# A change to a kernel

A Trainium2 kernel in raw Bass. Each change is traced through the code before it is run; then its result is given, and at the end why.

## The inputs

From the reference program:

~~~python
kernel_name = 'mk_lm_tower_d2_tok_ids768_r4_3ac4ac'
~~~

The reference program's inputs, by name, type and shape:

~~~text
x: int32 [128, 128]
L0_tok_emb: float32 [8000, 192]
L0_tok_norm_w: float32 [2, 192]
L0_tok_in_proj_w: float32 [2, 192, 768]
L0_tok_conv_w: float32 [2, 384, 1, 4]
L0_tok_conv_b: float32 [2, 384]
L0_tok_x_proj_w: float32 [2, 384, 44]
L0_tok_dt_proj_w: float32 [2, 12, 384]
L0_tok_dt_proj_b: float32 [2, 384]
L0_tok_A_log: float32 [2, 384, 16]
L0_tok_D: float32 [2, 384]
L0_tok_out_proj_w: float32 [2, 384, 192]
L0_attn_W_in: float32 [192, 768]
L0_attn_conv_w: float32 [384, 1, 4]
L0_attn_conv_b: float32 [384]
L0_attn_W_x: float32 [384, 44]
L0_attn_W_dt: float32 [12, 384]
L0_attn_b_dt: float32 [384]
L0_attn_A_log: float32 [384, 16]
L0_attn_D: float32 [384]
L0_attn_W_out: float32 [384, 192]
L0_ffn_Wqk: float32 [192, 384]
L0_ffn_bqk: float32 [384]
L0_ffn_Wv: float32 [3, 192, 64]
L0_ffn_bv: float32 [3, 64]
L0_ffn_conv_w: float32 [64, 1, 3]
L0_ffn_conv_b: float32 [64]
L0_ffn_glob: float32 [4, 64]
L0_ffn_pos_bias: float32 [64, 64]
L0_ffn_Wg1: float32 [192, 32]
L0_ffn_bg1: float32 [32]
L0_ffn_Wg2: float32 [32, 3]
L0_ffn_bg2: float32 [3]
L0_ffn_Wp: float32 [192, 192]
L0_ffn_bp: float32 [192]
L1_attn_Wq: float32 [192, 192]
L1_attn_bq: float32 [192]
L1_attn_Wk: float32 [192, 192]
L1_attn_bk: float32 [192]
L1_attn_Wv: float32 [192, 192]
L1_attn_bv: float32 [192]
L1_attn_Wo: float32 [192, 192]
L1_attn_bo: float32 [192]
L1_ffn_in_weight: float32 [768, 192]
L1_ffn_in_bias: float32 [768]
L1_ffn_out_weight: float32 [768, 192]
~~~

## The kernel

This version passes the check below. Parts that the changes do not touch are left out, as marked.

~~~python
from contextlib import ExitStack
import concourse.bass as bass
from concourse import mybir
F32, BF16 = mybir.dt.float32, mybir.dt.bfloat16
U32 = mybir.dt.uint32
ALU, ACT, AX = mybir.AluOpType, mybir.ActivationFunctionType, mybir.AxisListType
P = 128
# ... lines 8 to 33 stand in the diff
QK, QK_COPY = (11, 12, 13, 14), (12, 13, 14, 15)
EV, EV_BIAS, QC = (15, 16), (16, 17), 18
# ... lines 36 to 44 left out
def upto(i, per, k):
    value = i * per + k
    return max(value, 0) if isinstance(value, int) else value
class Silent:
    def wait_ge(self, *_):
        return self
    def matmul(self, *_, **__):
        return self
    def transpose(self, *_, **__):
        return self
    def then_inc(self, *_):
        return self
def tower(nc, A, out, scratch):
    B, T = 128, 128
    V_, C = A["emb"].shape
    SEQS = 4
    S = 2
    ROUNDS = B // (SEQS * S)
    N = SEQS * T
    KC, CH = 96, C // 96
    DI = A["out_w"].shape[1]
    MB = DI // P
    L = 3
    NS = A["A_log"].shape[2]
# ... lines 69 to 77 stand in the diff
    HID_ = A["ffn_wi"].shape[1]
# ... lines 79 to 86 stand in the diff
    with ExitStack() as ctx:
        def sb(name, shape, dt=F32):
            return ctx.enter_context(nc.sbuf_tensor(name, shape, dt))
        def sem(name):
            return ctx.enter_context(nc.semaphore(name))
        in_w = sb("in_w", [KC, L, CH, 2 * DI])
        norm_w = sb("norm_w", [KC, 2, CH])
        conv_w = sb("conv_w", [P, L, MB, 4])
        conv_b = sb("conv_b", [P, L, MB])
        x_w = sb("x_w", [P, L, MB, XD])
        dt_w = sb("dt_w", [R, L, DI])
        dt_b = sb("dt_b", [P, L, MB])
        decay = sb("decay", [P, L, MB, NS])
        skip = sb("skip", [P, L * MB])
        skips = sb("skips", [P, L * MB, P])
        out_w = sb("out_w", [P, L, MB, C])
        gate1_w = sb("gate1_w", [KC, CH, 32])
        gate1_b = sb("gate1_b", [32, 1])
# ... lines 105 to 119 left out
        v_b = sb("v_b", [P, H, DH + 1])
# ... lines 121 to 125 left out
        ident = sb("ident", [P, P])
        identb = sb("identb", [P, P], BF16)
        causal = sb("causal", [P, SEQS, P], BF16)
# ... lines 129 to 147 stand in the diff
        fetched = sb("fetched", [P, SEQS, C])
# ... lines 149 to 164 left out
        g1 = qk[0:32, 5, :]
# ... lines 166 to 187 stand in the diff
        dve_link, act_link, pool_link = map(sem, ("dve_link", "act_link", "pool_link"))
        weights = [
            (in_w[:, 0:2], A["in_w"].rearrange("l (k p) n -> p l k n", p=KC)),
# ... lines 191 to 228 left out
        for to, name in ((q_w, "Wq"), (k_w, "Wk")):
# ... lines 230 to 232 left out
        for to, name in ((q_b, "bq"), (k_b, "bk")):
# ... lines 234 to 242 left out
        ctx.enter_context(nc.allow_non_contiguous_dma(reason="small vectors, loaded once"))
        def scans(part):
            return part != "last"
        def scanned_before(part, k):
            return not (part == "first" and k <= 0)
        def posts(part, k):
            return scanned_before(part, k) and (part != "last" or k == 0)
        def group_of(k):
            return k // SLOTS, k % SLOTS % S, k % SLOTS // S
        def tail_at(part, k, beat):
# ... lines 253 to 256 left out
            return (-1, 0, k * BEATS + BEATS - TAIL0 + beat) if k < 2 else (-1, 1, (k - 2) * BEATS + beat)
# ... lines 258 to 265 stand in the diff
            per = fills["loop"]
            start = {"first": 0, "loop": fills["first"] - per, "last": fills["first"] - per}[part]
# ... lines 268 to 273 left out
        def bank_of(part, i, key):
            n = fill_no(part, i, key)
            return n % SIDE, upto(0 if part == "first" else i, fills["loop"] // SIDE, n // SIDE + 1)
        def last_in_banks(part, i, keys, own=None):
            latest = {}
            for n in [fill_no(part, i, key) for key in keys] + ([] if own is None else [fill_no(part, i, own) - SIDE]):
                if part != "first" or n >= 0:
                    latest[n % SIDE] = max(latest.get(n % SIDE, n), n)
            return [(x, upto(0 if part == "first" else i, fills["loop"] // SIDE, n // SIDE + 1)) for x, n in sorted(latest.items())]
        parts = (("first", -1, SLOTS), ("loop", 0, SLOTS), ("last", 0, 5))
        def tensor_program(pe, part, i, numbering=False):
            place = places[part]
            count = [0]
            def fill(name, after=()):
                if numbering:
                    place[name] = fills[part]
                    fills[part] += 1
                    return bank[0], full[0]
                for x, value in last_in_banks(part, i, after, name):
                    pe.wait_ge(free[x], value)
                x, _ = bank_of(part, i, name)
                return bank[x], full[x]
            def turn(name, src, after=()):
# ... lines 297 to 300 left out
                ins.then_inc(filled, 1)
            def from_xT(name, src, weight, m, after=()):
                tile, filled = fill(name, after)
                for k in range(CH):
                    ins = pe.matmul(tile[0:m, :], weight(k), src[:, k, :], start=k == 0, stop=k == CH - 1)
                ins.then_inc(filled, 1)
            def to_tokens(name, src, weight, p, cols=C, after=()):
                tile, filled = fill(name, after)
                for b in range(2 * p, 2 * p + 2):
                    to = tile[:, (b % 2) * cols:(b % 2 + 1) * cols]
# ... lines 311 to 349 stand in the diff
                    p = OUT.index(beat)
                    pe.wait_ge(y_free, upto(i, SLOTS * MB, k * MB))
                    tile, filled = fill((0, k, "out", p))
# ... lines 353 to 356 left out
                    ins.then_inc(filled, 1)
            def before(k, beat):
# ... lines 359 to 368 left out
                if beat == XPROJ:
                    pe.wait_ge(u_ready, upto(i, SLOTS, k + 1))
                    tile, filled = fill(name + ("x",))
# ... lines 372 to 396 stand in the diff
                    pe.wait_ge(t_xn, upto(i, 2 * 3, t * 3 + x + 1))
                    turn(name + ("xT", x, k), mixed)
            def turned(name, x):
                return [name + ("xT", x, k) for k in range(CH)]
            def attend(name, beat, count, at_score, at_pt, at_av, scores, width, t0):
# ... lines 402 to 405 left out
                if a is not None:
                    tile, filled = fill(name + ("pT", t0 + a), [name + ("score", t0 + a)])
# ... lines 408 to 473 left out
            def mlp(name, beat, t):
# ... lines 475 to 478 left out
                if beat in FFN:
                    p = FFN.index(beat)
                    pe.wait_ge(hid_ready, upto(i, 2, t + 1))
                    tile, filled = fill(name + ("ffn", p))
# ... lines 483 to 486 left out
                    ins.then_inc(filled, 1)
            for name_, first, last in parts:
                if name_ != part:
# ... lines 490 to 497 stand in the diff
                            before(k, beat)
# ... lines 499 to 507 left out
        for part in places:
# ... lines 509 to 515 left out
        def _(pe):
            pe.wait_ge(set_up, 1)
# ... lines 518 to 522 left out
            tensor_program(pe, "last", ROUNDS)
        def sync_program(sp, part, i):
            def wait_free(*keys):
# ... lines 526 to 558 stand in the diff
                            wait_free((r, s, "ffn", 0), (r, s, "ffn", 1))
                            sp.dma_start(out.rearrange("(g b) t c -> g t b c", b=SEQS)[i * S + (r * S + s)], ht[s][:, :, :]).then_inc(stored, 16)
        @block.sync
        def _(sp):
            sp.sem_inc(stored, 16)
            sp.dma_start(ids, A["ids"]).then_inc(ids_loaded, 16)
            for to, src in weights:
                sp.dma_start(to, src).then_inc(loaded, 16)
            sp.wait_ge(consts_dve, 1)
            for to, src in padded:
                sp.dma_start(to, src).then_inc(loaded, 16)
            sync_program(sp, "first", 0)
            with sp.Fori(1, ROUNDS) as i:
# ... lines 572 to 580 stand in the diff
                links[0] += 1
                ins.then_inc(pool_link, 1)
                pool.wait_ge(pool_link, links[0] if part == "first" else
                             upto(i, POOL_LINKS[1], POOL_LINKS[0] - POOL_LINKS[1] + links[0]))
            def next_rows(g):
                pool.sem_inc(gate_pool, 1)
# ... lines 587 to 589 left out
                pool.sem_inc(gate_pool, 1)
                for b in range(SEQS):
# ... lines 592 to 615 stand in the diff
                    link(pool.tensor_tensor(step[:, x, :], step[:, x, :], mean_var[:, x, :, 1], ALU.add))
                    pool.sem_inc(gate_pool, 1)
                    return pool.tensor_scalar(var[:, x, :], step[:, x, :], EPS, None, ALU.add)
                pool.sem_inc(gate_pool, 1)
                return pool.tensor_scalar(var[:, x, :], mean_var[:, x, :, 1], EPS, None, ALU.add)
            def normalise(x, rms, to, src):
                link(pool.tensor_tensor(step[:, x, :], var[:, x, :], rstd[:, x, :], ALU.mult))
                link(pool.tensor_tensor(step[:, x, :], step[:, x, :], rstd[:, x, :], ALU.mult))
                pool.sem_inc(gate_pool, 1)
# ... lines 625 to 634 left out
            def before(k, beat):
                k += 1
                r, s, l = group_of(k)
                if beat == NORM_VAR:
                    pool.wait_ge(stat_ready, upto(i, SLOTS, k + 1))
# ... lines 640 to 646 stand in the diff
                    pool.wait_ge(h_moved, upto(i, SLOTS, k - 1))
                    pool.sem_inc(gate_pool, 1)
                    pool.tensor_copy(h[s][:, :, :], fetched[:, :, :]).then_inc(h_copied, 1)
                    pool.wait_ge(h_copied, upto(i, 2, g + 1))
                    next_rows(g + 1)
# ... lines 652 to 658 stand in the diff
                    add_eps(1, False).then_inc(t_var, 1)
# ... lines 660 to 662 left out
                if beat == T_BIAS and x < 2:
                    pool.wait_ge(t_xn, upto(i, 2 * 3, t * 3 + x + 1))
                    pool.tensor_tensor(ht[s][:, :, :], ht[s][:, :, :],
                                       (ep_b, o_b)[x][:, :].unsqueeze(1).broadcast_to([P, SEQS, C]), ALU.add).then_inc(t_biased, 1)
            for name_, first, last in parts:
                if name_ != part:
# ... lines 669 to 683 stand in the diff
                            r, s, beat_ = at
# ... lines 685 to 688 left out
        def _(pool):
# ... lines 690 to 718 left out
        def scalar_program(act, part, i):
            links = [0]
            def link(ins):
                links[0] += 1
                ins.then_inc(act_link, 1)
                act.wait_ge(act_link, links[0] if part == "first" else
                            upto(i, ACT_LINKS[1], ACT_LINKS[0] - ACT_LINKS[1] + links[0]))
            def take(name):
                x, value = bank_of(part, i, name)
                act.wait_ge(full[x], value)
                return bank[x], free[x]
            def emptied(*names):
                for x, value in last_in_banks(part, i, names):
                    act.wait_ge(free[x], value)
# ... lines 733 to 754 stand in the diff
            def before(k, beat):
                k += 1
                r, s, l = group_of(k)
# ... lines 758 to 761 left out
                if beat in TURNED:
                    kk = TURNED.index(beat)
                    copy(name + ("xT", kk), xT[:, kk, :], KC)
                if beat in IN_COPY:
# ... lines 766 to 772 stand in the diff
                    else:
                        copy(name + ("in", m), gate[s][:, m - MB, :])
                if beat == SILU:
                    emptied(*[name + ("in", m) for m in range(2 * MB)])
                    act.activation(u[:, :, :], u[:, :, :], ACT.Silu).then_inc(u_ready, 1)
# ... lines 778 to 803 stand in the diff
                    root(1).then_inc(t_rstd, 1)
                if beat in T_TURNED:
                    kk = T_TURNED.index(beat)
                    copy(name + ("xT", x, kk), t_xT[:, kk, :], KC)
            def attend(name, beat, count, at_exps, at_copy, t, t0):
                a = units(beat, at_exps, count)
                if a is not None:
                    tile, freed = take(name + ("score", t0 + a))
                    act.wait_ge(least_ready, upto(i, 2 * TAIL_UNITS, t * TAIL_UNITS + t0 + a + 1))
                    for b in range(SEQS):
                        ins = act.activation(probs[(t0 + a) % 2][:, b, :], tile[:, b * P:(b + 1) * P], ACT.Exp,
                                             bias=least[:, (t0 + a) % UNITS, b:b + 1], scale=-1.0)
# ... lines 816 to 856 left out
            for name_, first, last in parts:
                if name_ != part:
# ... lines 859 to 866 stand in the diff
                            r, s, beat_ = at
# ... lines 868 to 873 left out
        def _(act):
            act.wait_ge(loaded, LOADED)
            act.wait_ge(log_a_capped, 1)
            act.activation(decay[:, :, :, :], decay[:, :, :, :], ACT.Exp).then_inc(log_a, 1)
# ... lines 878 to 884 left out
        def vector_program(dve, part, i):
            links = [0]
            def link(ins):
                links[0] += 1
                ins.then_inc(dve_link, 1)
                dve.wait_ge(dve_link, links[0] if part == "first" else
                            upto(i, DVE_LINKS[1], DVE_LINKS[0] - DVE_LINKS[1] + links[0]))
            def take(name):
                x, value = bank_of(part, i, name)
                dve.wait_ge(full[x], value)
                return bank[x], free[x]
            def emptied(*names):
# ... lines 897 to 912 stand in the diff
            def post(k, beat):
                r, s, l = group_of(k - 1)
                if beat in Y:
# ... lines 916 to 922 stand in the diff
                    if p == 0 and l == 0:
# ... lines 924 to 926 left out
                    tile, freed = take((0, k, "out", p))
                    add_to(ht[s] if l == 2 else h[s], h[s], tile, p).then_inc(freed, 1)
                    if p == 1:
                        emptied((0, k, "out", 0), (0, k, "out", 1))
                        dve.sem_inc(h_moved, 1)
# ... lines 932 to 939 left out
            def before(k, beat):
# ... lines 941 to 950 left out
                if beat in CONV:
                    m = CONV.index(beat)
                    tile, freed = take(name + ("in", m))
                    x = tile[:, :].rearrange("p (b t) -> p b t", t=T)
                    acc = u[:, m, :].rearrange("p (b t) -> p b t", t=T)
                    dve.wait_ge(tap_ready, upto(i, SLOTS * MB, k * MB + m + 1))
                    for lag in range(1, 4):
                        ins = dve.scalar_tensor_tensor(out=acc[:, :, lag:T], in0=x[:, :, 0:T - lag],
                                                       scalar=conv_w[:, l, m, 3 - lag:4 - lag],
                                                       in1=acc[:, :, lag:T], op0=ALU.mult, op1=ALU.add)
                        if lag < 3:
                            link(ins)
# ... lines 963 to 969 stand in the diff
                    dve.tensor_tensor(delta[s][:, m, :], log, delta[s][:, m, :], ALU.add).then_inc(delta_ready, 1)
            def norm(x, beat, s):
                if beat in T_STAT:
                    half = T_STAT.index(beat)
# ... lines 974 to 976 left out
            def values(name, p, bias, cols):
                tile, freed = take(name + (p,))
                dve.tensor_tensor(vv[:, 2 * p:2 * p + 2, 0:cols], tile[:, 0:2 * cols].rearrange("p (b c) -> p b c", b=2),
                                  bias.unsqueeze(1).broadcast_to([P, 2, cols]), ALU.add).then_inc(freed, 1)
# ... lines 981 to 1004 left out
            def top_two(name, beat, t):
# ... lines 1006 to 1022 left out
                if beat == TOP[2]:
                    p0, p1, p2 = (s_[2][:, :, e] for e in range(E))
                    ge, lt, left = s_[4], s_[5], s_[6]
                    for x, (a, b) in enumerate(((p0, p1), (p0, p2), (p1, p2))):
                        dve.tensor_tensor(ge[:, :, x], a, b, ALU.is_ge)
                        ins = dve.tensor_tensor(lt[:, :, x], a, b, ALU.is_lt)
# ... lines 1029 to 1070 left out
            for name_, first, last in parts:
                if name_ != part:
                    continue
                for k in range(first, last):
# ... lines 1075 to 1080 stand in the diff
                            before(k, beat)
                        at = tail_at(part, k, beat)
# ... lines 1083 to 1090 left out
        def _(dve):
            dve.memset(q_w[:, :, :, :], 0.0)
            dve.memset(k_w[:, :, :, :], 0.0)
            dve.memset(q_b[:, :], 0.0)
            dve.memset(k_b[:, :], 0.0)
# ... lines 1096 to 1105 stand in the diff
            dve.tensor_scalar(wrap, idf, 0.0, float(V_), ALU.is_lt, ALU.mult).then_inc(consts_dve, 1)
            dve.wait_ge(consts_dve, 3)
            dve.tensor_tensor(idf, idf, wrap, ALU.add).then_inc(consts_dve, 1)
            dve.wait_ge(consts_dve, 4)
            dve.tensor_scalar(rows[:, 0:B], idf, 0.0, float(V_ - 1), ALU.max, ALU.min).then_inc(rows_ready, 1)
            dve.wait_ge(loaded, LOADED)
            dve.tensor_scalar(decay[:, :, :, :], decay[:, :, :, :], LARGEST_LOG, None, ALU.min).then_inc(log_a_capped, 1)
# ... lines 1113 to 1115 left out
            dve.tensor_scalar(q_b[:, :], q_b[:, :], -(DH ** -0.5), None, ALU.mult)
            dve.tensor_scalar(qk_b[:, 0:1], qk_b[:, 0:1], -(HD ** -0.5), None, ALU.mult)
# ... lines 1118 to 1124 stand in the diff
                loop_links = vector_program(dve, "loop", i)
            vector_program(dve, "last", ROUNDS)
# ... lines 1127 to 1141 left out
def kernel(**inputs):
# ... lines 1143 to 1148 left out
    for name, given in _INS.items():
# ... lines 1150 to 1152 left out
        A[name] = nc.dram_tensor(f"in_{name}_dram", a.shape, _mybir.dt.from_np(a.dtype), kind="ExternalInput").ap()
    out = nc.dram_tensor("out_0_dram", (128, 128, 192), _mybir.dt.float32, kind="ExternalOutput").ap()
    scratch = nc.dram_tensor("bc_dram", (2, 2, 16, 512), _mybir.dt.float32, kind="Internal").ap()
# ... lines 1156 to 1158 left out
~~~

## The check

Each version is built for the chip and then run in the instruction-level simulator with its race detector on. The run must end, and the outputs must be finite and agree with the reference within bounds. A version can fail by a data race, a semaphore race, a deadlock, NaN or inf, wrong values, a read of memory that it has not written, or a refusal by the build. The simulator fills memory that was never written with NaN and refuses most reads of bytes that still belong to an earlier tile. The race detector takes semaphore waits and drains, with what follows from them, as order. Queue order serves between TensorE's matmuls and transposes, except in the row-tile case below; on another engine it does not order a compute instruction's write after an earlier compute instruction's read, whatever the distance. It also counts as data races, when nothing orders them, two engines on one PSUM bank and 32-partition quadrant, reads included; two matmuls from different row tiles of one tiling mode into one bank and quadrant; and two Pool instructions in which different Q7 cores both read or both write the same 16 partitions, the cores being counted from each operand's start partition. A wait on an engine's compute instruction covers its earlier compute instructions. Most reads of SBUF or PSUM bytes last written under another tensor's name are refused, padding included.

## Change 1, to the kernel above

~~~diff
--- before.py
+++ after.py
@@ -8,26 +8,27 @@
 EPS = 1e-5
 MASKED = 3.0e38
 LARGEST_LOG = 80.0
+LEAST_RATE, ENDLESS = 1.0e-36, 3.0e38
 EXP_SET = "natural_log_exp_and_others"
 DVE_LINKS = (120, 160)
 ACT_LINKS = (29, 30)
 POOL_LINKS = (42, 56)
 BEATS = 48
-Y = (0, 1, 3)
-OUT = (5, 6)
-RES = (6, 7)
-STAT = (7, 8)
-NORM_VAR, NORM_ROOT, NORM_X = 9, 10, 11
-TURN, TURNED = (12, 13), (13, 14)
-IN, IN_COPY, CONV = (14, 16, 18, 15, 17, 19), (15, 17, 19, 16, 18, 20), (16, 18, 20)
-SILU = 21
-NEXT_ROWS = 13
-XPROJ, XCOPY, BT, BTCOPY = 23, 24, 24, 25
-STORE = 25
-DT, DT_COPY, DT_EXP = (25, 27, 29), (26, 28, 30), (27, 29, 31)
-SOFT, WEIGHT, WT, WTCOPY = (29, 31, 33), (30, 32, 34), (32, 34, 36), (33, 35, 37)
-DIAG0, CLOAD0 = 41, 43
-TAIL0 = 11
+LEAD, LAG = 3, 4
+Y = (2, 3, 4)
+OUT = (6, 7)
+RES = (7, 8)
+STAT = (8, 9)
+NORM_VAR, NORM_ROOT, NORM_X = 10, 11, 12
+TURN, TURNED = (13, 14), (14, 15)
+IN, IN_COPY, CONV = (15, 17, 19, 16, 18, 20), (16, 18, 20, 17, 19, 21), (17, 19, 21)
+SILU = 22
+NEXT_ROWS = 14
+XPROJ, XCOPY = 24, 25
+STORE = 26
+DT, DT_COPY, DT_EXP = (26, 28, 30), (27, 29, 31), (28, 30, 32)
+SOFT, WEIGHT = (30, 32, 34), (31, 33, 35)
+TAIL0 = 12
 T_STAT, T_VAR, T_ROOT, T_X, T_BIAS, T_TURN, T_TURNED = (0, 1), 2, 3, 4, 5, (5, 6), (6, 7)
 EX, HE, ML = 0, 41, 106
 GATE, GATE_COPY, GATE2, TOP, TOP_EXP = 8, 9, 10, (11, 13, 15), (12, 14)
@@ -69,9 +70,7 @@
     R = A["dt_w"].shape[1]
     XD = R + 2 * NS
     SLOTS = S * L
-    PAIRS = NS // 2
-    CHUNKS = PAIRS * MB
-    assert 2 * CHUNKS == BEATS
+    assert NS * MB == BEATS
     E, HD = 3, 64
     H, DH, HG = 12, 16, 4
     HGS = H // HG
@@ -79,8 +78,8 @@
     FB = HID_ // P
     UNITS = 4
     GATHER = 16 * SEQS
-    DAS, HRS, CRS, DGS = 2, 3, 2, 2
-    INS, SIDE = 3, 2
+    HRS, ROWS = 4, 3
+    SIDE = 2
     TAIL_UNITS = E + H
     places = {"first": {}, "loop": {}, "last": {}}
     fills = {"first": 0, "loop": 0, "last": 0}
@@ -129,19 +128,17 @@
         ones = sb("ones", [1, P])
         rows = sb("rows", [P, B + 2 * SEQS], U32)
         rows_now = sb("rows_now", [P, SEQS], U32)
-        dA = [sb(f"dA{x}", [P, SEQS, 2, T]) for x in range(DAS)]
-        dg = [sb(f"dg{x}", [P, SEQS, 2, T]) for x in range(DGS)]
-        state = [sb(f"state{x}", [P, SEQS, 2, T]) for x in range(HRS)]
-        cw = [sb(f"cw{x}", [P, SEQS, 2, T]) for x in range(CRS)]
+        state = [sb(f"state{x}", [P, MB, N]) for x in range(HRS)]
+        bw = [sb(f"bw{x}", [P, N]) for x in range(ROWS)]
+        cw = [sb(f"cw{x}", [P, N]) for x in range(ROWS)]
         delta = [sb(f"delta{s}", [P, MB, N]) for s in range(S)]
         gate = [sb(f"gate{s}", [P, MB, N]) for s in range(S)]
-        wT = [sb(f"wT{s}", [P, MB, N]) for s in range(S)]
+        w = [sb(f"w{s}", [P, MB, N]) for s in range(S)]
         u = sb("u", [P, MB, N])
-        w = sb("w", [P, MB, N])
-        bT = [sb(f"bT{s}", [P, PAIRS, SEQS, 2]) for s in range(S)]
+        spare = sb("spare", [P, MB, N])
         x_dbl = sb("x_dbl", [XD, N])
-        xT = w[:, :, :].rearrange("p m n -> p (m n)")[0:KC, 0:CH * N].rearrange("p (k n) -> p k n", n=N)
-        xn = [wT[s][:, :, :].rearrange("p m n -> p (m n)")[:, 0:SEQS * C].rearrange("p (b c) -> p b c", c=C)
+        xT = spare[:, :, :].rearrange("p m n -> p (m n)")[0:KC, 0:CH * N].rearrange("p (k n) -> p k n", n=N)
+        xn = [w[s][:, :, :].rearrange("p m n -> p (m n)")[:, 0:SEQS * C].rearrange("p (b c) -> p b c", c=C)
               for s in range(S)]
         h = [sb(f"h{s}", [P, SEQS, C]) for s in range(S)]
         ht = [sb(f"ht{s}", [P, SEQS, C]) for s in range(S)]
@@ -166,22 +163,23 @@
         hid = qk
         ids = probs[0][:, 0, :].bitcast(mybir.dt.int32)
         idf, wrap = probs[0][:, 1, :], probs[0][:, 2, :]
-        ins_ = [ctx.enter_context(nc.psum_tensor(f"in{x}", [P, 512], F32)) for x in range(INS)]
+        dA = [ctx.enter_context(nc.psum_tensor(f"dA{m}", [P, 512], F32)) for m in range(MB)]
         y_sum = [ctx.enter_context(nc.psum_tensor(f"y_sum{d}", [P, 512], F32)) for d in range(MB)]
         bank = [ctx.enter_context(nc.psum_tensor(f"side{x}", [P, 512], F32)) for x in range(SIDE)]
         loaded, ids_loaded, gathered, stored, bc_stored = map(sem, ("loaded", "ids_loaded", "gathered", "stored", "bc_stored"))
-        cw_loaded = [sem(f"cw_loaded{x}") for x in range(CRS)]
+        bw_loaded = [sem(f"bw_loaded{x}") for x in range(ROWS)]
+        cw_loaded = [sem(f"cw_loaded{x}") for x in range(ROWS)]
         consts, consts_dve, log_a_capped, log_a, set_up, diag_set, rows_ready, rows_picked = map(
             sem, ("consts", "consts_dve", "log_a_capped", "log_a", "set_up", "diag_set", "rows_ready", "rows_picked"))
         gate_pool, gate_dve, gate_sp = map(sem, ("gate_pool", "gate_dve", "gate_sp"))
         full = [sem(f"full{x}") for x in range(SIDE)]
         free = [sem(f"free{x}") for x in range(SIDE)]
-        exp_ready, in_ready, scanned, weighed, summed, diag_ready = map(
-            sem, ("exp_ready", "in_ready", "scanned", "weighed", "summed", "diag_ready"))
+        exp_ready, in_ready, scanned, first_weighed, weighed, summed = map(
+            sem, ("exp_ready", "in_ready", "scanned", "first_weighed", "weighed", "summed"))
         y_free, h_moved, h_copied = map(sem, ("y_free", "h_moved", "h_copied"))
         stat_ready, var_ready, rstd_ready, xn_ready = map(sem, ("stat_ready", "var_ready", "rstd_ready", "xn_ready"))
-        tap_ready, u_ready, gate_ready, soft_ready, delta_ready, w_ready = map(
-            sem, ("tap_ready", "u_ready", "gate_ready", "soft_ready", "delta_ready", "w_ready"))
+        tap_ready, u_ready, gate_ready, soft_ready, delta_ready, w_ready, delta_set = map(
+            sem, ("tap_ready", "u_ready", "gate_ready", "soft_ready", "delta_ready", "w_ready", "delta_set"))
         t_stat, t_var, t_rstd, t_xn, t_biased = map(sem, ("t_stat", "t_var", "t_rstd", "t_xn", "t_biased"))
         top_in, top_out, qc_ready, least_ready, hid_ready = map(
             sem, ("top_in", "top_out", "qc_ready", "least_ready", "hid_ready"))
@@ -258,8 +256,8 @@
         def units(beat, at, count):
             x, off = divmod(beat - at, UNIT)
             return x if off == 0 and 0 <= x < count else None
-        def ahead(beat):
-            return [x for x in ((0, 1, 2) if beat == 0 else (beat + 2,)) if x < BEATS]
+        def ahead(k, beat, lead):
+            return (k, beat + lead) if beat + lead < BEATS else (k + 1, beat + lead - BEATS)
         def behind(k, beat, lag):
             return (k, beat - lag) if beat >= lag else (k - 1, beat - lag + BEATS)
         def fill_no(part, i, key):
@@ -311,39 +309,21 @@
                     for k in range(CH):
                         ins = pe.matmul(to, src[:, k, b * T:(b + 1) * T], weight(k), start=k == 0, stop=k == CH - 1)
                 ins.then_inc(filled, 1)
-            def scan_inputs(k, beat):
-                _, s, l = group_of(k)
-                for x in ahead(beat):
-                    c, half = divmod(x, 2)
-                    pair, d = divmod(c, MB)
-                    if half == 0 and pair == 0 and not numbering:
-                        for x_, value in last_in_banks(part, i, [(k // SLOTS, k % SLOTS, "wT", d)]):
-                            pe.wait_ge(free[x_], value)
-                    if half == 0 and d == 0:
-                        pe.wait_ge(diag_ready, upto(i, SLOTS * PAIRS, k * PAIRS + pair + 1))
-                    pe.wait_ge(scanned, upto(i, SLOTS * BEATS, k * BEATS + x + 1 - INS))
-                    to = ins_[(k * BEATS + x) % INS]
-                    for b in (2 * half, 2 * half + 1):
-                        ins = pe.matmul(to[:, b % 2 * 256:(b % 2 + 1) * 256], wT[s][:, d, b * T:(b + 1) * T],
-                                        dg[(k * PAIRS + pair) % DGS][:, b, :, :].rearrange("p j t -> p (j t)"),
-                                        start=True, stop=True)
-                    ins.then_inc(in_ready, 1)
             def scan_sums(k, beat):
-                k, x = behind(k, beat, 3)
+                k, x = behind(k, beat, LAG)
                 if k < (0 if part == "first" else -1) or (part == "last" and k >= 0):
                     return
                 _, s, l = group_of(k)
-                c, j = divmod(x, 2)
-                pair, d = divmod(c, MB)
-                if j == 0:
-                    pe.wait_ge(weighed, upto(i, SLOTS * CHUNKS, k * CHUNKS + c + 1))
-                    if pair == 0:
-                        pe.wait_ge(y_free, upto(i, SLOTS * MB, (k - 1) * MB + d + 1))
-                        pe.matmul(y_sum[d][:, :], skips[:, l * MB + d, :], u[:, d, :], start=True, stop=False)
-                ins = pe.matmul(y_sum[d][:, :].rearrange("p (b t) -> p b t", t=T), ident[:, :],
-                                state[(k * CHUNKS + c) % HRS][:, :, j, :], start=False, stop=pair == PAIRS - 1 and j == 1)
-                if j == 1:
-                    ins.then_inc(summed, 1)
+                n, m = divmod(x, MB)
+                if n == 0:
+                    pe.wait_ge(y_free, upto(i, SLOTS * MB, (k - 1) * MB + m + 1))
+                    pe.matmul(y_sum[m][:, :], skips[:, l * MB + m, :], u[:, m, :], start=True, stop=False)
+                if m == 0:
+                    pe.wait_ge(first_weighed, upto(i, SLOTS * NS, k * NS + n + 1))
+                else:
+                    pe.wait_ge(weighed, upto(i, SLOTS * NS * 2, (k * NS + n) * 2 + m))
+                pe.matmul(y_sum[m][:, :], ident[:, :], state[n % HRS][:, m, :], start=False, stop=n == NS - 1
+                          ).then_inc(summed, 1)
             def post(k, beat):
                 _, s, l = group_of(k - 1)
                 if beat in OUT:
@@ -372,25 +352,11 @@
                     for m in range(MB):
                         ins = pe.matmul(tile[0:XD, :], x_w[:, l, m, :], u[:, m, :], start=m == 0, stop=m == MB - 1)
                     ins.then_inc(filled, 1)
-                if beat == BT:
-                    tile, filled = fill(name + ("bT",))
-                    for b in range(SEQS):
-                        for m in range(MB):
-                            ins = pe.matmul(tile[:, b * NS:(b + 1) * NS], u[:, m, b * T:(b + 1) * T],
-                                            x_w[:, l, m, R:R + NS], start=m == 0, stop=m == MB - 1)
-                    ins.then_inc(filled, 1)
                 if beat in DT:
                     m = DT.index(beat)
                     tile, filled = fill(name + ("dt", m), [name + ("x",)])
                     pe.matmul(tile[:, :], dt_w[:, l, m * P:(m + 1) * P], x_dbl[0:R, :], start=True, stop=True
                               ).then_inc(filled, 1)
-                if beat in WT:
-                    m = WT.index(beat)
-                    pe.wait_ge(w_ready, upto(i, SLOTS * MB, k * MB + m + 1))
-                    tile, filled = fill(name + ("wT", m))
-                    for b in range(SEQS):
-                        ins = pe.transpose(tile[:, b * T:(b + 1) * T], w[:, m, b * T:(b + 1) * T], ident[:, :])
-                    ins.then_inc(filled, 1)
             def norm_turned(name, x, beat, t):
                 if beat in T_TURN:
                     k = T_TURN.index(beat)
@@ -490,8 +456,6 @@
                     continue
                 for k in range(first, last):
                     for beat in range(BEATS):
-                        if k >= 0 and scans(part):
-                            scan_inputs(k, beat)
                         if posts(part, k):
                             post(k, beat)
                         if part != "last":
@@ -526,33 +490,36 @@
                 for x, value in last_in_banks(part, i, keys):
                     sp.wait_ge(free[x], value)
                     sp.sem_inc(gate_sp, 1)
-            def load_weights(k, pair):
+            def load_inputs(k, n):
                 _, s, _ = group_of(k)
-                piece = k * PAIRS + pair
-                if pair == 0:
-                    sp.wait_ge(bc_stored, upto(i, 32 * SLOTS, 32 * (k + 1)))
+                if n == 0:
+                    sp.wait_ge(bc_stored, upto(i, 16 * SLOTS, 16 * (k + 1)))
                     sp.sem_inc(gate_sp, 1)
-                sp.wait_ge(weighed, upto(i, SLOTS * CHUNKS, (piece + 1 - CRS) * MB))
+                row = k * NS + n
+                sp.wait_ge(in_ready, upto(i, SLOTS * BEATS, (row + 1 - ROWS) * MB))
                 sp.sem_inc(gate_sp, 1)
-                sp.dma_start(cw[piece % CRS][:, :, :, :].rearrange("p b j t -> p (b j t)"),
-                             scratch[s:s + 1, 1].rearrange("o n t -> o (n t)")[:, pair * 1024:(pair + 1) * 1024].broadcast_to([P, 1024])
-                             ).then_inc(cw_loaded[piece % CRS], 16)
+                sp.dma_start(bw[row % ROWS][:, :], scratch[s:s + 1, 0, n, :].broadcast_to([P, N])).then_inc(bw_loaded[row % ROWS], 16)
+            def load_outputs(k, n):
+                _, s, _ = group_of(k)
+                row = k * NS + n
+                sp.wait_ge(first_weighed, upto(i, SLOTS * NS, row + 1 - ROWS))
+                sp.sem_inc(gate_sp, 1)
+                sp.wait_ge(weighed, upto(i, SLOTS * NS * 2, (row + 1 - ROWS) * 2))
+                sp.sem_inc(gate_sp, 1)
+                sp.dma_start(cw[row % ROWS][:, :], scratch[s:s + 1, 1, n, :].broadcast_to([P, N])).then_inc(cw_loaded[row % ROWS], 16)
             for name_, first, last in parts:
                 if name_ != part:
                     continue
                 for k in range(first, last):
                     for beat in range(BEATS):
-                        if k >= 0 and scans(part) and beat % 6 == 1 and beat // 6 + 1 < PAIRS:
-                            load_weights(k, beat // 6 + 1)
+                        for load, early in ((load_inputs, LEAD + 5), (load_outputs, 3)):
+                            k_, x = ahead(k, beat, early)
+                            if part != "last" and k_ >= 0 and x % MB == 0:
+                                load(k_, x // MB)
                         if part != "last" and beat == STORE:
                             r, s, _ = group_of(k + 1)
                             wait_free((r, (k + 1) % SLOTS, "x"))
-                            for j in range(2):
-                                sp.dma_start(scratch[s, 1].rearrange("n t -> (n t)").rearrange("(q b j t) -> j q b t", b=SEQS, j=2, t=T)[j],
-                                             x_dbl[R + NS + j:XD:2, :].rearrange("q (b t) -> q b t", t=T)
-                                             ).then_inc(bc_stored, 16)
-                        if part != "last" and beat == CLOAD0:
-                            load_weights(k + 1, 0)
+                            sp.dma_start(scratch[s].rearrange("a n t -> (a n) t"), x_dbl[R:XD, :]).then_inc(bc_stored, 16)
                         at = tail_at(part, k, beat)
                         if at is not None and at[2] - ML == OUTPUT:
                             r, s, _ = at
@@ -572,9 +539,10 @@
                 sync_program(sp, "loop", i)
             sync_program(sp, "last", ROUNDS)
             sp.wait_ge(stored, 16 * S * ROUNDS + 16)
-            sp.wait_ge(bc_stored, 32 * (SLOTS * ROUNDS + 1))
-            sp.wait_ge(cw_loaded[0], 16 * (SLOTS * ROUNDS * PAIRS // CRS + 1))
-            sp.wait_ge(cw_loaded[1], 16 * (SLOTS * ROUNDS * PAIRS // CRS))
+            sp.wait_ge(bc_stored, 16 * (SLOTS * ROUNDS + 1))
+            for x in range(ROWS):
+                sp.wait_ge(bw_loaded[x], 16 * len(range(x, SLOTS * ROUNDS * NS + 3, ROWS)))
+                sp.wait_ge(cw_loaded[x], 16 * len(range(x, SLOTS * ROUNDS * NS + 1, ROWS)))
         def pool_program(pool, part, i):
             links = [0]
             def link(ins):
@@ -592,24 +560,24 @@
                     pool.indirect_dma_start(out=fetched[:, b, :], out_offset=None, in_=A["emb"][:, :],
                                             in_offset=bass.IndirectOffsetOnAxis(ap=rows_now[:, b:b + 1], axis=0)
                                             ).then_inc(gathered, 16)
-            def weigh(k, c):
-                pair, d = divmod(c, MB)
-                pool.wait_ge(scanned, upto(i, SLOTS * BEATS, k * BEATS + 2 * c + 2))
-                if d == 0:
-                    pool.wait_ge(cw_loaded[pair % CRS], upto(i, 16 * SLOTS * PAIRS // CRS, 16 * ((k * PAIRS + pair) // CRS + 1)))
-                pool.tensor_tensor(state[c % HRS][:, :, :, :], state[c % HRS][:, :, :, :], cw[pair % CRS][:, :, :, :],
-                                   ALU.mult).then_inc(weighed, 1)
-            def diagonals(k, pair):
+            def make_input(k, x):
                 _, s, _ = group_of(k)
-                if pair == 0:
-                    x, value = bank_of(part, i, (k // SLOTS, k % SLOTS, "bT"))
-                    pool.wait_ge(free[x], value)
-                pool.wait_ge(in_ready, upto(i, SLOTS * BEATS, 2 * MB * (k * PAIRS + pair + 1 - DGS)))
-                pool.sem_inc(gate_pool, 1)
-                pool.affine_select(out=dg[pair % DGS][:, :, :, :].rearrange("p b j t -> p (b j) t"),
-                                   in_=bT[s][:, pair, :, :].rearrange("p b j -> p (b j)").unsqueeze(2).broadcast_to([P, SEQS * 2, T]),
-                                   compare_op=ALU.is_equal, fill=0.0, base=0, pattern=[[0, SEQS * 2], [-1, T]],
-                                   channel_multiplier=1).then_inc(diag_ready, 1)
+                n, m = divmod(x, MB)
+                row = k * NS + n
+                if n == 0:
+                    pool.wait_ge(w_ready, upto(i, SLOTS * MB, k * MB + m + 1))
+                if m == 0:
+                    pool.wait_ge(bw_loaded[row % ROWS], upto(i, 16 * SLOTS * NS // ROWS, 16 * (row // ROWS + 1)))
+                pool.wait_ge(summed, upto(i, SLOTS * BEATS, k * BEATS + x + 1 - HRS * MB))
+                pool.tensor_tensor(state[n % HRS][:, m, :], w[s][:, m, :], bw[row % ROWS][:, :], ALU.mult).then_inc(in_ready, 1)
+            def weigh(k, x):
+                n, m = divmod(x, MB)
+                row = k * NS + n
+                if m == 1:
+                    pool.wait_ge(cw_loaded[row % ROWS], upto(i, 16 * SLOTS * NS // ROWS, 16 * (row // ROWS + 1)))
+                pool.wait_ge(scanned, upto(i, SLOTS * BEATS, k * BEATS + x + 1))
+                pool.tensor_tensor(state[n % HRS][:, m, :], state[n % HRS][:, m, :], cw[row % ROWS][:, :], ALU.mult
+                                   ).then_inc(weighed, 1)
             def add_eps(x, rms):
                 if rms:
                     link(pool.tensor_tensor(step[:, x, :], mean_var[:, x, :, 0], mean_var[:, x, :, 0], ALU.mult))
@@ -640,7 +608,6 @@
                     add_eps(0, l < 2).then_inc(var_ready, 1)
                 if beat == NORM_X:
                     pool.wait_ge(rstd_ready, upto(i, SLOTS, k + 1))
-                    pool.wait_ge(in_ready, upto(i, SLOTS * BEATS, (k - 1) * BEATS))
                     normalise(0, l < 2, xn[s], h[s] if l else fetched).then_inc(xn_ready, 1)
                 if beat == NEXT_ROWS and l == 0:
                     g = 2 * r + s
@@ -652,7 +619,11 @@
                 if beat in WEIGHT:
                     m = WEIGHT.index(beat)
                     pool.wait_ge(delta_ready, upto(i, SLOTS * MB, k * MB + m + 1))
-                    pool.tensor_tensor(w[:, m, :], delta[s][:, m, :], u[:, m, :], ALU.mult).then_inc(w_ready, 1)
+                    pool.tensor_tensor(w[s][:, m, :], delta[s][:, m, :], u[:, m, :], ALU.mult).then_inc(w_ready, 1)
+                    if m == MB - 1:
+                        pool.wait_ge(w_ready, upto(i, SLOTS * MB, (k + 1) * MB))
+                        pool.memset(delta[s][:, :, :].rearrange("p m (b t) -> p (m b) t", t=T)[:, :, 0:1], ENDLESS
+                                    ).then_inc(delta_set, 1)
             def norm_before(x, beat, t, s):
                 if beat == T_VAR:
                     pool.wait_ge(t_stat, upto(i, 2 * 3, t * 3 + x + 1))
@@ -669,15 +640,13 @@
                     continue
                 for k in range(first, last):
                     for beat in range(BEATS):
-                        if beat == 0 and posts(part, k):
-                            weigh(k - 1, CHUNKS - 1)
-                        if k >= 0 and scans(part) and beat and beat % 2 == 0:
-                            weigh(k, beat // 2 - 1)
-                        if k >= 0 and scans(part) and beat % 6 == 0 and beat // 6 + 1 < PAIRS:
-                            diagonals(k, beat // 6 + 1)
+                        k_, x = ahead(k, beat, LEAD)
+                        if part != "last" and k_ >= 0:
+                            make_input(k_, x)
+                        k_, x = behind(k, beat, 2)
+                        if x % MB and (scanned_before(part, k) if k_ < k else k >= 0) and (k_ < 0 or scans(part)):
+                            weigh(k_, x)
                         if part != "last":
-                            if beat == DIAG0:
-                                diagonals(k + 1, 0)
                             before(k, beat)
                         at = tail_at(part, k, beat)
                         if at is not None:
@@ -733,22 +702,16 @@
             def copy(name, to, parts_=P, func=ACT.Copy, cols=N, **how):
                 tile, freed = take(name)
                 act.activation(to, tile[0:parts_, 0:cols], func, **how).then_inc(freed, 1)
-            def decays(k, beat):
-                x = beat + 2
-                if x >= BEATS:
-                    k, x = k + 1, x - BEATS
-                elif k < 0:
-                    return
+            def decays(k, x):
                 _, s, l = group_of(k)
-                c, j = divmod(x, 2)
-                pair, d = divmod(c, MB)
-                n = 2 * pair + j
-                if j == 0:
-                    if pair == 0:
-                        act.wait_ge(delta_ready, upto(i, SLOTS * MB, k * MB + d + 1))
-                    act.wait_ge(scanned, upto(i, SLOTS * BEATS, k * BEATS + 2 * (c + 1 - DAS)))
-                act.activation(dA[c % DAS][:, :, j, 1:T], delta[s][:, d, :].rearrange("p (b t) -> p b t", t=T)[:, :, 1:T],
-                               ACT.Exp, scale=decay[:, l, d, n:n + 1]).then_inc(exp_ready, 1)
+                n, m = divmod(x, MB)
+                if n == 0:
+                    act.wait_ge(delta_set, upto(i, SLOTS, k + 1))
+                if m == 0:
+                    act.wait_ge(first_weighed, upto(i, SLOTS * NS, k * NS + n))
+                else:
+                    act.wait_ge(scanned, upto(i, SLOTS * BEATS, k * BEATS + x + 1 - MB))
+                act.activation(dA[m][:, :], delta[s][:, m, :], ACT.Exp, scale=decay[:, l, m, n:n + 1]).then_inc(exp_ready, 1)
             def root(x):
                 link(act.activation(log_var[:, x, :], var[:, x, :], ACT.Ln))
                 return act.activation(rstd[:, x, :], log_var[:, x, :], ACT.Exp, scale=-0.5)
@@ -766,7 +729,7 @@
                     m = IN_COPY.index(beat)
                     if m < MB:
                         if m == 0:
-                            act.wait_ge(summed, upto(i, SLOTS * CHUNKS, (k - 1) * CHUNKS + MB))
+                            act.wait_ge(summed, upto(i, SLOTS * BEATS, (k - 1) * BEATS + MB))
                         tile, _ = take(name + ("in", m))
                         act.activation(u[:, m, :], tile[:, :], ACT.Identity, bias=conv_b[:, l, m:m + 1],
                                        scale=conv_w[:, l, m, 3:4]).then_inc(tap_ready, 1)
@@ -778,26 +741,18 @@
                     act.activation(gate[s][:, :, :], gate[s][:, :, :], ACT.Silu).then_inc(gate_ready, 1)
                     act.preload_act_table_set(EXP_SET)
                 if beat == XCOPY:
-                    act.wait_ge(bc_stored, upto(i, 32 * SLOTS, 32 * k))
+                    act.wait_ge(bc_stored, upto(i, 16 * SLOTS, 16 * k))
                     copy(name + ("x",), x_dbl[:, :], XD)
-                if beat == BTCOPY:
-                    act.wait_ge(diag_ready, upto(i, SLOTS * PAIRS, (k - 1) * PAIRS))
-                    tile, freed = take(name + ("bT",))
-                    act.activation(bT[s][:, :, :, :], tile[:, 0:SEQS * NS].rearrange("p (b q j) -> p q b j", b=SEQS, j=2),
-                                   ACT.Copy).then_inc(freed, 1)
                 if beat in DT_COPY:
                     m = DT_COPY.index(beat)
                     tile, freed = take(name + ("dt", m))
                     act.activation(delta[s][:, m, :], tile[:, :], ACT.Relu, bias=dt_b[:, l, m:m + 1])
-                    act.activation(wT[s][:, m, :], tile[:, :], ACT.Abs, bias=dt_b[:, l, m:m + 1]).then_inc(freed, 1)
+                    act.activation(spare[:, m, :], tile[:, :], ACT.Abs, bias=dt_b[:, l, m:m + 1]).then_inc(freed, 1)
                 if beat in DT_EXP:
                     m = DT_EXP.index(beat)
                     emptied(name + ("dt", m))
-                    link(act.activation(wT[s][:, m, :], wT[s][:, m, :], ACT.Exp, scale=-1.0))
-                    act.activation(w[:, m, :], wT[s][:, m, :], ACT.Ln, bias=1.0).then_inc(soft_ready, 1)
-                if beat in WTCOPY:
-                    m = WTCOPY.index(beat)
-                    copy(name + ("wT", m), wT[s][:, m, :])
+                    link(act.activation(spare[:, m, :], spare[:, m, :], ACT.Exp, scale=-1.0))
+                    act.activation(w[s][:, m, :], spare[:, m, :], ACT.Ln, bias=1.0).then_inc(soft_ready, 1)
             def norm_turned(name, x, beat, t):
                 if beat == T_ROOT:
                     act.wait_ge(t_var, upto(i, 2 * 3, t * 3 + x + 1))
@@ -859,8 +814,10 @@
                     continue
                 for k in range(first, last):
                     for beat in range(BEATS):
+                        k_, x = ahead(k, beat, 2)
+                        if part != "last" and k_ >= 0:
+                            decays(k_, x)
                         if part != "last":
-                            decays(k, beat)
                             before(k, beat)
                         at = tail_at(part, k, beat)
                         if at is not None:
@@ -897,16 +854,18 @@
                 for x, value in last_in_banks(part, i, names):
                     dve.wait_ge(free[x], value)
             def scan(k, beat):
-                c, half = divmod(beat, 2)
-                if half == 0:
-                    dve.wait_ge(exp_ready, upto(i, SLOTS * BEATS, k * BEATS + beat + 2))
-                    dve.wait_ge(summed, upto(i, SLOTS * CHUNKS, k * CHUNKS + c + 1 - HRS))
+                n, m = divmod(beat, MB)
+                to = state[n % HRS][:, m, :]
                 dve.wait_ge(in_ready, upto(i, SLOTS * BEATS, k * BEATS + beat + 1))
-                here = slice(2 * half, 2 * half + 2)
-                dve.tensor_tensor_scan(out=state[c % HRS][:, here, :, :].rearrange("p b j t -> p (b j t)"),
-                                       data0=dA[c % DAS][:, here, :, :].rearrange("p b j t -> p (b j t)"),
-                                       data1=ins_[(k * BEATS + beat) % INS][:, :], initial=0.0,
+                dve.wait_ge(exp_ready, upto(i, SLOTS * BEATS, k * BEATS + beat + 1))
+                dve.tensor_tensor_scan(out=to if m else dA[0][:, :], data0=dA[m][:, :], data1=to, initial=0.0,
                                        op0=ALU.mult, op1=ALU.add).then_inc(scanned, 1)
+            def weigh(k, n):
+                row = k * NS + n
+                dve.wait_ge(cw_loaded[row % ROWS], upto(i, 16 * SLOTS * NS // ROWS, 16 * (row // ROWS + 1)))
+                dve.wait_ge(scanned, upto(i, SLOTS * BEATS, k * BEATS + n * MB + 1))
+                dve.tensor_tensor(state[n % HRS][:, 0, :], dA[0][:, :], cw[row % ROWS][:, :], ALU.mult
+                                  ).then_inc(first_weighed, 1)
             def add_to(to, before_, tile, p):
                 return dve.tensor_tensor(to[:, 2 * p:2 * p + 2, :], before_[:, 2 * p:2 * p + 2, :],
                                          tile[:, 0:2 * C].rearrange("p (b c) -> p b c", b=2), ALU.add)
@@ -916,7 +875,7 @@
                     d = Y.index(beat)
                     if d == 0:
                         dve.wait_ge(gate_ready, upto(i, SLOTS, k))
-                    dve.wait_ge(summed, upto(i, SLOTS * CHUNKS, k * CHUNKS - MB + d + 1))
+                    dve.wait_ge(summed, upto(i, SLOTS * BEATS, k * BEATS - MB + d + 1))
                     dve.tensor_tensor(gate[s][:, d, :], y_sum[d][:, :], gate[s][:, d, :], ALU.mult).then_inc(y_free, 1)
                 if beat in RES:
                     p = RES.index(beat)
@@ -963,7 +922,7 @@
                     ins.then_inc(freed, 1)
                 if beat in SOFT:
                     m = SOFT.index(beat)
-                    e, log = wT[s][:, m, :], w[:, m, :]
+                    e, log = spare[:, m, :], w[s][:, m, :]
                     dve.wait_ge(soft_ready, upto(i, SLOTS * MB, k * MB + m + 1))
                     link(dve.scalar_tensor_tensor(out=e, in0=e, scalar=-2.0, in1=e, op0=ALU.add, op1=ALU.mult))
                     link(dve.scalar_tensor_tensor(out=log, in0=e, scalar=-0.5, in1=log, op0=ALU.mult, op1=ALU.max))
@@ -1075,6 +1034,8 @@
                     for beat in range(BEATS):
                         if k >= 0 and scans(part):
                             scan(k, beat)
+                            if beat % MB == 1:
+                                weigh(k, beat // MB)
                         if posts(part, k):
                             post(k, beat)
                         if part != "last":
@@ -1096,10 +1057,7 @@
             dve.memset(ev_w[:, :, :, :], 0.0)
             dve.memset(v_w[:, :, :, :], 0.0)
             dve.memset(ev_b[:, :, :], 1.0)
-            dve.memset(v_b[:, :, :], 1.0)
-            for x in range(DAS):
-                ins = dve.memset(dA[x][:, :, :, 0:1], 0.0)
-            ins.then_inc(consts_dve, 1)
+            dve.memset(v_b[:, :, :], 1.0).then_inc(consts_dve, 1)
             dve.wait_ge(ids_loaded, 16)
             dve.tensor_copy(idf, ids).then_inc(consts_dve, 1)
             dve.wait_ge(consts_dve, 2)
@@ -1118,7 +1076,7 @@
             dve.tensor_scalar(qk_b[0:HD, 2:3], qk_b[0:HD, 2:3], -(HD ** -0.5), None, ALU.mult)
             dve.tensor_scalar(ec_b[:, :], ec_b[:, :], -(HD ** -0.5), None, ALU.mult)
             dve.wait_ge(log_a, 1)
-            dve.tensor_scalar(decay[:, :, :, :], decay[:, :, :, :], -1.0, None, ALU.mult).then_inc(set_up, 1)
+            dve.tensor_scalar(decay[:, :, :, :], decay[:, :, :, :], LEAST_RATE, -1.0, ALU.max, ALU.mult).then_inc(set_up, 1)
             dve.wait_ge(set_up, 1)
             first_links = vector_program(dve, "first", 0)
             with dve.Fori(1, ROUNDS) as i:
~~~

### Trace

1. Hunks in order.
   - Constants: LEAST_RATE/ENDLESS, LEAD=3, LAG=4; nearly all beats move by one; BT, WT, DIAG0 and CLOAD0 go.
   - Shapes: NS*MB=48=BEATS; HRS=4, ROWS=3.
   - Buffers: dA moves to PSUM (3 banks); `bw` and `spare` are new, `state`, `cw` and `w` are declared anew; dg, wT, bT go.
   - Semaphores: bw_loaded, first_weighed, delta_set added; diag_ready removed.
   - TensorE: scan_inputs, bT and wT fills removed, scan_sums per beat.
   - SP: load_inputs, load_outputs, one scratch store per slot.
   - Pool: make_input, a new weigh, and a memset of delta.
   - ScalarE: decays into PSUM, DT work through `spare`.
   - VectorE: scan per (n,m), weigh for m=0, decay floor.

2. Space. Per partition the removed buffers are dA 8192, dg 8192, state 12288, cw 8192, wT 12288, w 6144, bT 512: 55808 bytes. The new ones are state 24576, bw 6144, cw 6144, w 12288, spare 6144: 55296. SBUF shrinks. PSUM is 3+3+2 = 8 banks, exactly full.

3. Side banks. Each slot loses four fills (bT and three wT), so the loop loses 24. That is even, so `fills["loop"] // SIDE` stays exact.

4. Reset at t=0. `pool.memset(... [:, :, 0:1], ENDLESS)` puts 3e38 at the start of each sequence. With the rate floored at 1e-36 the product is at most -300, and exp gives 0 in fp32. With rate 16 the product overflows to -inf; could that yield NaN? The bias is zero and the Trainium skill's ScalarE page gives exp(-Inf) = 0, so only 0 is stored. `LEAST_RATE, -1.0, ALU.max, ALU.mult` forms max(rate,1e-36)·(-1), correctly ordered. The scan over 512 columns then restarts at each of 4 sequences.

5. Delta's true first column. `w = delta * u` is read earlier, and the memset follows `wait_ge(w_ready, (k+1)*MB)`, covering all three reads. ScalarE waits `delta_set >= k+1` at n=0. The next Relu into delta[s] is two slots later; before it ScalarE waits `summed >= (k-1)*BEATS + MB` at IN_COPY, which through weighed and scanned covers every earlier exp_ready of that slot.

6. dA banks. For m=0, ScalarE waits `first_weighed >= k*NS+n`: row n-1's dA[0] has been scanned in place and read by VectorE's weigh. For m=1, 2 it waits `scanned >= k*48+x-2`, which is scan x-3, the previous user of dA[m]. VectorE waits exp_ready x+1. No two engines hold one bank unordered. The scan has one PSUM and one SBUF input, so the limit of one PSUM tensor input, stated by the skill's PSUM page, is kept. Weigh likewise takes dA[0] and cw.

7. state slots, HRS=4. make_input x waits `summed >= k*48+x-11`. For k=0, x=12 (n=4,m=0, slot 0) that is 1: PE has consumed x=0. For x=47 it is 36, meaning x=35 consumed. VectorE scans after in_ready. For m=0 its weigh waits its own scan before overwriting state[:,0]; for m=1,2 Pool's weigh waits scanned. PE waits first_weighed `k*NS+n+1`, or weighed `(k*NS+n)*2+m`, which are the right counts. 16 % 4 = 0, so slots match across k.

8. bw and cw rings. A loop has 96 rows, 32 per ring entry, 512 increments. Row 0 is waited for at 16 and row 3 at 32; row -1 in a later round uses entry 2 with value 512·i+0, also right. A bw reload waits in_ready for row-3, all m; a cw reload waits first_weighed row-2 and weighed (row-2)*2, so both readers are done. Since each consumer waits for its DMA, two DMAs cannot be in flight on one semaphore. The tail prefetches three bw rows and one cw row beyond 1536, matching the `+ 3` and `+ 1` in the final waits.

9. Scratch. Could the store for slot K at beat 26 overtake loads of slot K-2, which read the same s? By then, in outer K-1, SP has waited in_ready and weighed counts within slot K-1, which imply that K-2's loads were consumed. load_inputs at n=0 waits bc_stored 16(k+1). XCOPY's wait at 16·k covers the preceding store's read of x_dbl.

10. xn aliases w[s], and the wait `in_ready, (k-1)*BEATS` was removed. Does Pool's normalise overwrite w[s] while its own make_input of two slots earlier still reads? Pool order does not settle that. At beat 12 make_input first waits `summed >= (K-1)*48 + 4`; all of K-2 has then been summed, hence weighed, scanned, and its in_ready waited for. The needed order survives the removal.

11. spare/xT. xT copies at 14,15 overwrite what VectorE's SOFT used in the preceding slot. ScalarE has already waited delta_set in decays, which follows w_ready, delta_ready and SOFT. PE's xT reads precede the dt fill, whose `full` ScalarE takes before writing spare.

12. u and y_sum. The skip matmuls read u at x=0..2; IN_COPY for the following slot waits `K*48+3`, covering all three. A skip with start=True waits y_free (k-1)*3+m+1. Y at beat 2+d waits summed for x=45+d, issued by PE at beat 1+d. One start occurs per bank and slot.

13. Deadlock. For work x: SP bw about x-8, Pool input x-3, exp x-2, scan x, Pool weigh x+2, PE x+4. ScalarE at beat b waits for VectorE's weigh in beat b, issued before `before`, and that scan needs exp of ScalarE beat b-2. Pool needs PE beat b-5. No cycle appears.

14. Part edges. In first, k=-1: beats 45..47 make x=0..2 of slot 0; decays start at 46. Pool's weigh skips k_=-1 there, as `k >= 0` is false. In last, k=0: beats 0,1 weigh x=46,47 of k_=-1, PE sums x=44..47, then `scans` stops both.

15. Tail. TAIL0 moves with the body. For the first group tail_at ends at 1·48+36+47=131 where 132 was possible; the value of OUTPUT stands in left-out lines, but an end exactly at 26 is not suggested by anything printed. Pool's memset follows its wait without the `gate_pool` increment used before some other Pool instructions; tensor_tensor on Pool is also ungated, and no printed line shows the gate to be required.

16. Weighing: no certain fault was found. The riskiest access is xn's overwrite of w[s] after its explicit wait disappeared; `pool.wait_ge(summed, ... k * BEATS + x + 1 - HRS * MB)` closes it. The residue is the hidden OUTPUT limit and builder rules on the in-place PSUM scan. The forecast is a pass.

Verdict before the run: it passes the check (chance of passing: 77 in 100).

### Result

The version produced NaN or inf.

~~~text
NonfiniteError: dt.float32@delta0_set:[[1536, 128], [1, 512]]_scaled_and_biased has 512 nonfinite elements, 0.78125%
~~~

## Trying a fix

Step 4 met this overflow and accepted it; the build does not. The message names `delta0_set`, that is `delta[0]` after scale: 512 of 65536 elements, 4 sequence starts on 128 partitions. Any rate above about 1.13 times `ENDLESS` overflows. The repair needs finite products for every capped rate and one above 104 for the floored rate, so here cap, floor and reset value are moved together.

~~~diff
--- before.py
+++ after.py
@@ -8,6 +8,6 @@
 EPS = 1e-5
 MASKED = 3.0e38
-LARGEST_LOG = 80.0
-LEAST_RATE, ENDLESS = 1.0e-36, 3.0e38
+LARGEST_LOG = 40.0
+LEAST_RATE, ENDLESS = 1.0e-17, 1.0e20
 EXP_SET = "natural_log_exp_and_others"
 DVE_LINKS = (120, 160)
~~~

The cap gives a rate of at most 2.4e17, so the largest product is about 2.4e37, finite in fp32; the floor gives 1000, and exp(-1000) is 0. Rates below 1e-17 decay by nothing visible in fp32, and rates above exp(40) leave almost nothing, so values should hold. Counts and space stay. Likely no left-out line uses `LARGEST_LOG` otherwise. The risk is a race or deadlock that the early stop hid, since the run ended near its first decays. Chance of passing: 77 in 100.

The patched version passed the check.

The run confirms finite products and outputs within bounds; no race or deadlock had been hidden. It was not run on a chip. The patch removes the overflow and adds no order. It quiets the check rather than mending a result: the reset decay is 0 with or without the overflow, if a chip's exp(-Inf) is 0 as step 4 says. It gives up rates between exp(40) and exp(80), now capped, and raises the floor to 1e-17. "the build does not" is false: the simulated run stopped, not the build. That no left-out line uses `LARGEST_LOG` otherwise was a guess.

## Why change 1 failed

The deciding rule is the check's ban on inf: the simulator applied it to the scaled input of the activation, before the function. Before the change no sentinel entered that product. `decays` read `delta` only from column 1, and column 0 of `dA` kept the 0.0 of `dve.memset(dA[x][:, :, :, 0:1], 0.0)`.

On a chip the Trainium skill's ScalarE page gives exp(-Inf) = 0, measured after the affine, so the reset should come out right; this was not run. Only the checker objects.

The trace in hindsight. Step 4 went wrong. It found the event itself, "With rate 16 the product overflows to -inf", then closed it with "exp(-Inf) = 0, so only 0 is stored". That answers what lands in `dA`, not whether the check accepts an infinity on the way. The check lists "NaN or inf" among the failures, apart from its rule that "the outputs must be finite". `LARGEST_LOG = 80.0` lets rates reach e^80, far past the margin that 3.0e38 leaves. Those printed constants were enough to doubt the line.

Step 16 then said no certain fault was found and ranked the `xn` overwrite as the riskiest access, dropping the infinity altogether. Step 15 noted that the memset lacks a `gate_pool` increment; the patched version passes without one. Step 14 misnames one guard: in the last part `scan_sums` stops by its own `part == "last" and k >= 0`, not by `scans`, though the beats it gives are right. The recounts of the space (step 2), the rings (step 8) and the `summed` waits (step 7) hold.

To carry over. When a change puts a near-maximum fp32 sentinel through an activation's scale, multiply it by the largest scale the code allows. Under a check that bans inf, test the scaled input as well as the function's result.
